# A change to a kernel

A Trainium2 kernel in raw Bass. Each change is traced through the code before it is run; then its result is given, and at the end why.

## The inputs

From the reference program:

~~~python
kernel_name = 'mk_gnn_ffn_d1_gnn_r8_8d9202'
~~~

The reference program's inputs, by name, type and shape:

~~~text
x: float32 [6250, 256]
src: int32 [206250]
dst: int32 [206250]
L0_gnn_W: float32 [256, 256]
L0_gnn_b: float32 [256]
L0_gnn_prelu_a: float32 [256]
L0_ffn_Wr: float32 [256, 8]
L0_ffn_br: float32 [8]
L0_ffn_W1: float32 [8, 256, 512]
L0_ffn_b1: float32 [8, 512]
L0_ffn_W2: float32 [8, 512, 256]
L0_ffn_b2: float32 [8, 256]
L0_ffn_gamma: float32 [256]
L0_ffn_beta: float32 [256]
~~~

## The kernel

This version passes the check below. Parts that the changes do not touch are left out, as marked.

~~~python
import itertools
from contextlib import ExitStack
import concourse.bass as bass
from concourse import mybir
ALU = mybir.AluOpType
ACT = mybir.ActivationFunctionType
AXX = mybir.AxisListType.X
F32 = mybir.dt.float32
F32R = mybir.dt.float32r
BF16 = mybir.dt.bfloat16
I32 = mybir.dt.int32
U32 = mybir.dt.uint32
ds = bass.ds
P = 128
# ... lines 15 to 17 left out
GN = 8
GROUPS = P // GN
CPG = 3
# ... lines 21 to 23 left out
STEPS = 4
SG = GROUPS // STEPS
SC = SG * CPG
PAIR = 2
HALF = 64
BOTH = HALF + ROWS
# ... lines 30 to 35 left out
GCH = 35
# ... lines 37 to 43 left out
def gnn_ffn_kernel(nc, a, out, E):
    x, src, dst, pairs = a["x"], a["src"], a["dst"], a["pairs"]
    N, D = out.shape
    NX, _, F = a["W1"].shape
    T = -(-N // P)
    REST = N - (T - 1) * P
    KD, KF = D // P, F // P
    COLS = edge_columns(E)
    EDGES = P * COLS
# ... lines 53 to 58 left out
    WIN_AT = [sum(hi - lo for lo, hi in WIN[:j]) * SG for j in range(CPG + 1)]
    HSTEPS = COLS // SC
    SEG = COLS // SEGS
    POS_BITS = SEG.bit_length()
    RSTEPS = SEGS * USED // SC
    NRANGE = COLS // RANGE
    BATCH = P * U
    MAXB = -(-EDGES // BATCH) + 1
    BIG = float(EDGES)
    CAP = float(-(-N * CAPACITY_FACTOR // NX))
    GT = 3
    NG = (T - 1) // GT
    HELD, FIRST, SQUARED, FIX_FROM, EARLY = 24, 12, 22, 22, 16
    FIX_ENDS = [min(HELD, max(0, t + 1 - FIX_FROM)) for t in range(T)]
    ROOT_AT, KEY_AT = 13, 7
    SPLIT = HELD + 3
    HOT_AT, COUNT_AT = SPLIT + 1, SPLIT + 6
# ... lines 76 to 82 stand in the diff
    GATHERED = sorted(d for first in GFIRST for d in range(first, T - 3, GCYCLE))
    FROM = 2
    DENSE = [d for d in range(T) if d not in GATHERED]
    ND, NGATH, ITEMS = len(DENSE), len(GATHERED), GCH + 1
    NP = (ND + 1) // 2
    def even_runs(cols):
        at = 0
        while at < len(cols):
            n = 1
            while at + n < len(cols) and cols[at + n] - cols[at + n - 1] == cols[min(at + 1, len(cols) - 1)] - cols[at]:
                n += 1
            yield at, n, cols[at], cols[at + 1] - cols[at] if n > 1 else 1
            at += n
    def picks(cols, every):
        for r in range(every):
            for at, n, col, step in even_runs(cols[r::every]):
                first = r + at * every
# ... lines 100 to 105 left out
    LAST = (ND - 1) % 2
    assert DENSE[ND - 3:] == [T - 3, T - 2, T - 1] and NGATH % len(GFIRST) == 0 and ROWS <= HALF
    def items(i, s):
        lo = FROM
        for m, d in enumerate(GATHERED):
            hi = DENSE.index(d + 1) + 1
            q, n = (i - lo) * STEPS + s, (hi - lo) * STEPS - 1
# ... lines 113 to 117 left out
        m, lo, hi = items(i, s)
        return [m * GCH + j for j in range(lo, hi) if j < GCH]
    def followers(i, s):
        return [n + RING for n in chunks(i, s) if n + RING < NGATH * GCH] if i < ND else []
    assert T % 4 == 1 and T == NG * GT + 1 and NG % 2 == 0
    assert T * P << POS_BITS < 1 << 24 and COLS % SEGS == 0 and SEG <= 256 and SEGS * USED % SC == 0
    assert HSTEPS % 2 == 0 and STEPS % 2 == 0 and KEYS <= 512 and MID <= 256
# ... lines 125 to 127 left out
    with ExitStack() as ctx:
        def sb(name, shape, dt=F32):
            return ctx.enter_context(nc.sbuf_tensor(name, shape, dt))
        def sem(name):
            return ctx.enter_context(nc.semaphore(name))
# ... lines 133 to 140 left out
        dinv = sb("dinv", [P, T])
        eps = sb("eps", [P, 1])
        neg_half = sb("neg_half", [P, 1])
        bias_bc = sb("bias_bc", [P, D])
# ... lines 145 to 171 left out
        hot_win = [[hot_key[:, k, WIN_AT[j]:WIN_AT[j + 1]].rearrange("p (b n c) -> p b n c", b=SG // PAIR, c=PAIR) for j in range(CPG)] for k in range(2)]
# ... lines 173 to 188 left out
        agg = sb("agg", [P, D])
        neg = sb("neg", [P, D])
# ... lines 191 to 198 left out
        TAB_AT = ADJ_AT + 2 * P * T * WORD
        REGION_END = TAB_AT + T * 2 * D * WORD
        W1_AT = ADJ_AT - EARLY_W1 * KD * F * WORD
        assert (NX - EARLY_W1) * KD * F <= P * T and LAST == 1
# ... lines 203 to 205 left out
        def tenants(at, end=REGION_END):
            place_at = [at]
# ... lines 208 to 221 left out
        W = room("W", [P, KD, D + 1])
        below = room("below", [P, NCUT, 2 * HALF])
        before = room("before", [T, NCUT, T])
# ... lines 225 to 240 left out
        tab = tenants(TAB_AT)("tab", [P, T, 2 * D], F32R)
        room = tenants(ADJ_AT)
        adj = [room(f"adj{k}", [P, P * T], F32R) for k in range(2)]
# ... lines 244 to 262 left out
        high = room("high", [P, COLS], BF16)
# ... lines 264 to 299 left out
        bank_pairs = [ctx.enter_context(nc.psum_tensor(f"banks{i}", [P, 2, 512], F32)) for i in range(4)]
        banks = [bank_pairs[i // 2][:, i % 2, :] for i in range(8)]
        h_ps, turn_ps, deg = banks[0:2], banks[2:4], banks[4]
        cum_ps, off_ps, flag_ps = banks[5], banks[6], banks[7]
        adj_ps, acc, zsum, rt_ps = banks[0:SG], banks[4:6], banks[6], banks[7]
        first_ps = banks[4:7]
        acc_row = banks[6]
        edge_ps = banks[7][:, 0:2 * BOTH]
        lim_ps = banks[0:2]
        table_ps = [banks[2][0:1, 128 * k:128 * k + T] for k in range(3)]
        zt_ps, h1_ps, y_ps = banks[0:2], banks[2:6], banks[6:8]
# ... lines 311 to 354 left out
        lo_made = sem("lo_made")
        h_kept = sem("h_kept")
        list_in = [sem(f"list_in{k}") for k in range(2)]
        own_dst_made = sem("own_dst_made")
        hot_row_made = sem("hot_row_made")
        row_in = [sem(f"row_in{u}") for u in range(RING)]
        row_used = sem("row_used")
        tile_by_sp = [sem(f"tile_by_sp{k}") for k in range(2)]
        x1_by_sp = [sem(f"x1_by_sp{k}") for k in range(2)]
        raw_in = [sem(f"raw_in{k}") for k in range(2)]
        raw_free = sem("raw_free")
        decoded = sem("decoded")
        edges_turned = sem("edges_turned")
        turned_kept = sem("turned_kept")
        hot_ready = sem("hot_ready")
        bank_ready = sem("bank_ready")
# ... lines 371 to 376 stand in the diff
        tile_in = [sem(f"tile_in{k}") for k in range(2)]
        x1_stored = [sem(f"x1_stored{k}") for k in range(2)]
        x1_out = sem("x1_out")
        zacc_clear = sem("zacc_clear")
        zsum_done = sem("zsum_done")
        g_dst_in = sem("g_dst_in")
        g_consts = sem("g_consts")
        g_pro = sem("g_pro")
        h_stored = sem("h_stored")
        lim_turned = sem("lim_turned")
        table_made = sem("table_made")
        table_ready = sem("table_ready")
        src_in = [sem(f"src_in{h}") for h in range(len(PARTS))]
        dst_in = sem("dst_in")
        dst_free = sem("dst_free")
        rows_in = [sem(f"rows_in{u}") for u in range(U)]
# ... lines 393 to 442 left out
        def sums_free(eng, d):
            eng.wait_ge(epi, d * EPI + (2 * EPI + 2))
        def tile(buf, t):
            return buf[:, ds(t, 1), :].rearrange("p o d -> p (o d)")
        def high_part(t):
            return tab[:, t, 0:D]
        def low_part(t):
            return tab[:, t, D:2 * D]
# ... lines 451 to 461 left out
        def block_edges(eng, d):
            return (eng.value_load(table[0:1, 0, ds(d, 1)], min_val=0, max_val=EDGES),
                    eng.value_load(table[0:1, 1, ds(d, 1)], min_val=1, max_val=MAXB),
                    eng.value_load(table[0:1, 2, ds(d, 1)], min_val=0, max_val=MAXB * T))
        def x1_group(g, n):
            return x1_dram[ds(g * (GT * P), n * P), :].rearrange("(t p) d -> p t d", p=P)
# ... lines 468 to 470 left out
        def first_layer(e, cols):
            return W1a[:, ds(e, 1), :, cols].rearrange("p o k f -> p (o k) f")
        def load_W2(eng, k):
            eng.wait_ge(rt, ROUTE_IX)
            e = chosen(eng, k)
            eng.dma_start(b2e[:, k, :], a["b2"][ds(e, 1), :].to_broadcast([P, D])).then_inc(b2_in[k], 16)
            eng.dma_start(W2e[:, k, :, :], a["W2"][ds(e, 1), :, :].rearrange("e (k p) d -> p (e k) d", p=P)).then_inc(w2_in[k], 16)
        @block.sync
        def _(sp):
            sp.sem_inc(res_free, 2)
            sp.dma_start(dst_all[:, 0:COLS], dst[0:EDGES].rearrange("(p c) -> p c", p=P)).then_inc(edges_in, 16)
            with nc.allow_non_contiguous_dma(reason="the edge after each partition's last, once"):
# ... lines 483 to 488 left out
            for buf, name in ((bias_bc, "b"), (slope_bc, "prelu_a")):
# ... lines 490 to 494 left out
            def load_list(m):
                at = sp.value_load(list_starts[0:1, m:m + 1], min_val=0, max_val=2 * EDGES)
                sp.dma_start(lists[:, m % 2, :, :], pairs.rearrange("e s -> (e s)")[ds(at, 2 * P * GCH)].rearrange("(p c s) -> p c s", c=GCH, s=2)).then_inc(list_in[m % 2], 16)
            with sp.If(is_dense(sp)):
                for d in range(2):
                    sp.dma_start(xin[:, d, :], x[d * P:(d + 1) * P, :]).then_inc(tile_by_sp[d], 16)
                for lo, hi in TABLE_PARTS:
# ... lines 502 to 505 left out
                    sp.dma_start(h_table[lo * P:hi * P, :].rearrange("(t p) d -> p t d", p=P), tab[:, lo:hi, :].bitcast(F32)).then_inc(h_kept, 16)
# ... lines 507 to 510 left out
                for d in range(T):
                    sp.wait_ge(epi, d * EPI + (2 * EPI + 5))
# ... lines 513 to 526 left out
            with sp.Else():
# ... lines 528 to 530 left out
                sp.dma_start(h_table.rearrange("(t p) d -> p t d", p=P), tab[:, :, :].bitcast(F32)).then_inc(h_stored, 16)
                sp.wait_ge(table_ready, 1)
                with sp.Fori(0, T) as d:
                    start, n, first = block_edges(sp, d)
                    with sp.Fori(0, n) as j:
                        b = first + j
                        at = nc.s_assert_within(start + j * BATCH, 0, EDGES, skip_runtime_bounds_check_because="a block's last batch starts before its last edge")
                        def edges(t, lo, hi):
                            return t[ds(at, BATCH)].rearrange("(p u) -> p u", u=U)[:, lo:hi]
# ... lines 540 to 546 left out
            def store(t, kk, n):
                sp.wait_ge(done, t * 2 + (2 * GT * 2 + 2))
                sp.dma_start(out[ds(t * P, n), :], res[0:n, kk, :]).then_inc(res_stored[kk], 16)
# ... lines 550 to 564 left out
        def _(pool):
# ... lines 566 to 597 left out
            def load_tile(d, k):
                g.dma_start(xin[:, k, :], x[ds(d * P, P), :]).then_inc(tile_in[k], 16)
# ... lines 600 to 602 left out
            def store_x1(d, k):
                hold(pool, epi, d * EPI + (2 * EPI + 5))
                g.dma_start(x1_dram[ds(d * P, P), :], x1[:, k, :]).then_inc(x1_stored[k], 16)
# ... lines 606 to 614 left out
            with pool.If(is_dense(pool)):
# ... lines 616 to 636 left out
                def ends(i):
                    for n in followers(i, STEPS - 1):
                        gather(n)
                    if i % 2 and i + 5 < ND:
                        load_edges((i + 5) // 2)
                    for s in range(STEPS - 1):
# ... lines 643 to 650 left out
                for i in range(ND):
# ... lines 652 to 658 left out
                pool.wait_ge(acc_ready, T - 1)
                load_W1(EARLY_W1, NX)
            with pool.Else():
# ... lines 662 to 683 left out
                pool.wait_ge(acc_ready, T)
# ... lines 685 to 687 left out
            def power(t):
                hold(pool, norm, t * NORM + 3 * NORM)
                g.tensor_tensor(rstdf[:, ds(t, 1)], vare[:, ds(t, 1)], neg_half[:, :], ALU.pow).then_inc(pow_ready, 1)
# ... lines 691 to 711 left out
        def _(dve):
# ... lines 713 to 720 left out
            dve.sem_inc(epi, 2 * EPI)
# ... lines 722 to 741 left out
            step(v.scalar_tensor_tensor(out=mark[1][:, :], in0=dst_all[:, 0:COLS], scalar=float(1 << POS_BITS), in1=position[:, :],
                                        op0=ALU.mult, op1=ALU.add))
            dve.wait_ge(w_mean, 1)
            for k in range(KD):
                v.scalar_tensor_tensor(out=W[:, k, 1:D + 1], in0=cum_ps[:, 0:D], scalar=-1.0 / D, in1=W[:, k, 1:D + 1],
                                       op0=ALU.mult, op1=ALU.add).then_inc(w_centred, 1)
            dve.wait_ge(rise_made, 1)
            settled()
            step(v.scalar_tensor_tensor(out=mark[0][:, :], in0=rise[:, :], scalar=0.0, in1=mark[1][:, :], op0=ALU.is_gt, op1=ALU.mult))
# ... lines 751 to 757 left out
            v.tensor_scalar(over_run[:, :], runs[:, :, USED], 0.0, None, ALU.is_gt, ALU.add, accum_out=overfull[:, :]).then_inc(found, 1)
# ... lines 759 to 780 left out
            with dve.If(by_runs(dve)):
                for c in range(RSTEPS):
# ... lines 783 to 791 left out
                    v.tensor_tensor(hot_run[k], hot_run[k], by_pair(2), ALU.mult).then_inc(ones_ready, 1)
                    if c:
                        x_stats(dve_tiles[c - 1:c])
            with dve.Else():
                pro[0] = among
                x_stats(dve_tiles[0:RSTEPS - 1])
                def degree_step(c, k):
                    dve.wait_ge(counted, c + 1)
                    one_hot(hot_src[:, k, :, :], iota_src[:, :, :], low7[:, ds(c * SC, SC)]).then_inc(ones_ready, 1)
                    one_hot(hot_blk[k], iota_src[:, 0:T, :], high[:, ds(c * SC, SC)]).then_inc(ones_ready, 1)
# ... lines 802 to 805 left out
                v.tensor_copy(high[:, :], high_i[:, :]).then_inc(gen_hist, 1)
# ... lines 807 to 810 left out
            at = RSTEPS - 1
# ... lines 812 to 814 left out
            x_stats(dve_tiles[at:at + 2])
            settled()
            step(v.tensor_scalar(row_key[:, :], row_g[:, :], float(-KEYS), float(-MID), ALU.mult, ALU.add))
# ... lines 818 to 822 left out
            v.tensor_scalar(deg_loop[:, :], deg_sb[:, :], 1.0, None, ALU.add).then_inc(deg_kept, 1)
            def root_of(lo, hi):
                v.scalar_tensor_tensor(out=scale[:, lo:hi], in0=xmv[:, lo:hi, 1], scalar=LN_EPS, in1=deg_loop[:, lo:hi],
                                       op0=ALU.add, op1=ALU.mult).then_inc(root_in, 1)
# ... lines 827 to 829 left out
            x_stats(dve_tiles[at + 2:at + 3])
# ... lines 831 to 833 left out
            v.scalar_tensor_tensor(out=first_key[:, :], in0=block_key[:, :], scalar=float(P * T), in1=row_key[:, :].to_broadcast([BOTH, NP]),
                                   op0=ALU.mult, op1=ALU.add).then_inc(decoded, 1)
            x_stats(dve_tiles[at + 3:at + 7])
# ... lines 837 to 839 left out
            step(v.scalar_tensor_tensor(out=later[:, 0, :], in0=cut[:, 0, :], scalar=float(P), in1=cut[:, 2, :], op0=ALU.add, op1=ALU.min))
# ... lines 841 to 845 left out
            step(v.scalar_tensor_tensor(out=later[:, 1, :], in0=later[:, 0, :], scalar=float(P), in1=cut[:, 4, :], op0=ALU.add, op1=ALU.min))
# ... lines 847 to 850 left out
            v.tensor_scalar(width[:, :, :], width[:, :, :], float(P), None, ALU.is_gt, ALU.add, accum_out=lost[:, :]).then_inc(lost_made, 1)
            v.tensor_scalar(wide_block[:, :], wide_block[:, :], float(P * GCH), None, ALU.is_gt, ALU.add, accum_out=over_wide[:, :]).then_inc(lost_made, 1)
            step(v.tensor_scalar(pick[:, 0, :], cut[:, 0, :], row_is[:, 0:1], None, ALU.mult))
            settled()
            step(v.scalar_tensor_tensor(out=pick[:, 1, :], in0=later[:, 0, :], scalar=row_is[:, 1:2], in1=pick[:, 0, :], op0=ALU.mult, op1=ALU.add))
            settled()
            step(v.scalar_tensor_tensor(out=pick[:, 0, :], in0=later[:, 1, :], scalar=row_is[:, 2:3], in1=pick[:, 1, :], op0=ALU.mult, op1=ALU.add))
            settled()
            for lo, hi, cols in HALVES:
                for slots, blocks in cols:
                    v.tensor_scalar(starts[lo:hi, slots], pick[lo:hi, 0, blocks], 2.0, None, ALU.mult).then_inc(starts_ready, 1)
            for slots, blocks in LISTED:
                v.tensor_scalar(list_starts[:, slots], pick[0:1, 0, blocks], 2.0, None, ALU.mult).then_inc(starts_ready, 1)
            dve.wait_ge(root_made, 2)
            v.reciprocal(dinv[:, :], sd[:, :]).then_inc(scale_ready, 1)
            v.reciprocal(scale[:, 0:FIRST], sd1[:, 0:FIRST]).then_inc(scale_ready, 1)
            x_stats(dve_tiles[at + 7:at + 9])
            dve.wait_ge(flag_made, 1)
            v.tensor_copy(flag[:, :], flag_ps[0:1, 0:1]).then_inc(flag_ready, 1)
            x_stats(dve_tiles[at + 9:])
# ... lines 871 to 879 left out
            def low_of(t):
                dve.wait_ge(hi_made, t - HELD + 1)
                v.scalar_tensor_tensor(out=low_part(t), in0=h_ps[t % 2][:, 1:D + 1], scalar=scale[:, t:t + 1],
                                       in1=high_part(t).bitcast(F32), op0=ALU.mult, op1=ALU.subtract).then_inc(lo_made, 1)
            def fix_low(t):
                dve.wait_ge(hi_fixed, t + 1)
                v.scalar_tensor_tensor(out=low_part(t), in0=unscaled(t), scalar=scale[:, t:t + 1],
                                       in1=high_part(t).bitcast(F32), op0=ALU.mult, op1=ALU.subtract).then_inc(lo_fixed, 1)
            def last_tiles(between):
                lows = FIX_ENDS[HELD - 3]
                for t in range(lows):
                    fix_low(t)
                for t in range(HELD, T):
                    low_of(t)
                    if t in between:
                        between[t]()
                    for u in range(FIX_ENDS[t - 3], FIX_ENDS[t - 2]):
                        fix_low(u)
# ... lines 898 to 910 stand in the diff
                v.scalar_tensor_tensor(out=neg[:, :], in0=agg[:, :], scalar=0.0, in1=slope_bc[:, :], op0=ALU.min, op1=ALU.mult).then_inc(epi, 1)
                dve.wait_ge(epi, e + 3)
                v.scalar_tensor_tensor(out=agg[:, :], in0=agg[:, :], scalar=0.0, in1=neg[:, :], op0=ALU.max, op1=ALU.add).then_inc(epi, 1)
            def x1_stats(d, k, alone):
                e = d * EPI + 2 * EPI
                dve.wait_ge(epi, e + 4)
                if alone:
                    dve.wait_ge(tile_in[k], d * 16 + 16)
                    dve.wait_ge(x1_out, d + 2)
                else:
                    landed, value = tile_landed(d)
                    dve.wait_ge(landed, value)
                    if d >= 2:
                        landed, value = x1_landed(d - 2)
                        dve.wait_ge(landed, value)
                v.tensor_tensor(x1[:, k, :], xin[:, k, :], agg[:, :], ALU.add).then_inc(epi, 1)
                hold(dve, epi, e + 5)
                v.bn_stats(stats[:, :], x1[:, k, :]).then_inc(epi, 1)
                hold(dve, epi, e + 6)
                v.bn_aggr(mvb[:, :], stats[:, :]).then_inc(epi, 1)
            dve.wait_ge(zacc_clear, 1)
            def x1_norm(d, k, n=P):
                hold(dve, sd2_made, d * 2 + 2)
                v.reciprocal(rstd[:, ds(d, 1)], sd[:, 0:1]).then_inc(epi, 1)
                hold(dve, epi, d * EPI + 3 * EPI)
                dve.wait_ge(zsum_done, d + 2)
                v.scalar_tensor_tensor(out=zacc[0:n, :], in0=x1[0:n, k, :], scalar=rstd[0:n, ds(d, 1)], in1=zacc[0:n, :],
                                       op0=ALU.mult, op1=ALU.add).then_inc(zsum_done, 1)
            def shifts(lo, hi, means):
                dve.wait_ge(epi, (hi + 2) * EPI)
                v.scalar_tensor_tensor(out=shift[:, lo:hi], in0=means, scalar=-1.0, in1=rstd[:, lo:hi], op0=ALU.mult, op1=ALU.mult).then_inc(shift_ready, 1)
            def shift_total():
                dve.wait_ge(shift_ready, 1)
                v.tensor_reduce(shift_sum[:, :], shift[:, 0:T - 1], AXX, ALU.add).then_inc(shift_ready, 1)
            with dve.If(is_dense(dve)):
                def decode(q):
# ... lines 947 to 952 left out
                    v.scalar_tensor_tensor(out=place_row[:, :], in0=blk_i[:, :], scalar=float(-P), in1=source, op0=ALU.mult, op1=ALU.add).then_inc(decoded, 1)
                    v.scalar_tensor_tensor(out=wide[:, :], in0=target, scalar=float(T), in1=blk_i[:, :], op0=ALU.mult, op1=ALU.add).then_inc(decoded, 1)
                    dve.wait_ge(decoded, q * 4 + 4)
                    dve.sem_inc(raw_free, 1)
                    v.tensor_scalar(key_row[:, :], wide[:, :], first_key[:, q:q + 1], float(MID), ALU.add, ALU.min).then_inc(decoded, 1)
                def add_loop(i):
                    dve.wait_ge(bank_kept, i * (STEPS * SG) + (STEPS * SG + SG))
                    own = adj[i % 2][:, DENSE[i] * P:(DENSE[i] + 1) * P]
                    v.tensor_tensor(own, own.bitcast(F32), ident[:, :], ALU.add).then_inc(loop_added, 1)
                def rows_turned(b, v_):
                    at = b % 2 * HALF
                    return turned[:, b // 2 % 2, v_, at:at + ROWS]
                def source_rows(b, s):
# ... lines 966 to 968 left out
                    dve.wait_ge(bank_ready, b * (STEPS * SG) + (s + 1) * SG)
                    v.tensor_tensor(hot_src[:, kk, :, :].rearrange("p n (j c) -> p n j c", j=CPG), iota_src[:, :, :].rearrange("p n (j c) -> p n j c", j=CPG),
                                    rows_turned(b, 0).rearrange("p (o j g) -> p o j g", o=1, j=CPG)[:, :, :, s * SG:(s + 1) * SG].to_broadcast([P, P, CPG, SG]),
                                    ALU.is_equal).then_inc(hot_ready, 1)
                def key_rows(b, s, j):
                    lo, hi = WIN[j]
                    at = j * GROUPS + s * SG
                    shape = [P, SG // PAIR, hi - lo, PAIR]
                    v.tensor_tensor(hot_win[s % 2][j], iota_key[:, lo:hi, :].rearrange("p (o n) c -> p o n c", o=1).to_broadcast(shape),
                                    rows_turned(b, 1)[:, at:at + SG].rearrange("p (b o c) -> p b o c", o=1, c=PAIR).to_broadcast(shape),
# ... lines 979 to 983 left out
                def own_nodes(i):
                    for s in range(STEPS):
                        m, lo, hi = items(i, s)
                        if lo == 0 and hi:
# ... lines 988 to 990 left out
                            v.tensor_scalar(own_dst[:, :], lists[:, m % 2, :, 1], -1.0, float(P * GATHERED[m]), ALU.mult, ALU.add).then_inc(own_dst_made, 1)
                def rows_of(b):
# ... lines 993 to 996 left out
                    if b % 2 and b + 1 < ND:
# ... lines 998 to 1001 left out
                    if beside:
                        x1_sum(d - 1, acc_row)
# ... lines 1004 to 1008 left out
                    elif b > 1:
                        x1_sum(d, acc[k])
                    hot_step(b, 3)
                    if beside:
                        x1_norm(d - 1, (d - 1) % 2)
                        x1_sum(d, acc[k])
# ... lines 1015 to 1020 left out
                for s in range(STEPS):
                    at = HOT_AT + s * (1 + CPG)
                    between[at] = lambda s=s: source_rows(0, s)
                    for j in range(CPG):
                        between[at + 1 + j] = lambda s=s, j=j: key_rows(0, s, j)
                last_tiles(between)
                v.tensor_copy(ident_r[:, :], ident[:, :]).then_inc(consts, 1)
                for b in range(1, ND):
                    rows_of(b)
            with dve.Else():
# ... lines 1031 to 1052 left out
                gstep(v.scalar_tensor_tensor(out=hit[:, :, :], in0=cand[:, :, :], scalar=float(1 - P), in1=hit[:, :, :], op0=ALU.is_ge, op1=ALU.mult))
                gsettled()
                gstep(v.scalar_tensor_tensor(out=cand[:, :, :], in0=over_blocks(gpos), scalar=-BIG, in1=hit[:, :, :], op0=ALU.add, op1=ALU.mult))
# ... lines 1056 to 1058 left out
                gstep(v.scalar_tensor_tensor(out=cand[:, :, :], in0=over_blocks(gpos), scalar=float(RANGE), in1=hit[:, :, :], op0=ALU.add, op1=ALU.mult))
# ... lines 1060 to 1066 left out
                gstep(v.scalar_tensor_tensor(out=span[:, 0:1], in0=span[:, 0:1], scalar=BIG, in1=span[:, 1:2], op0=ALU.add, op1=ALU.min))
# ... lines 1068 to 1070 left out
                gstep(v.tensor_scalar(over[:, :], batch_starts[:, :], span[:, 2:3], None, ALU.is_lt, ALU.add, accum_out=span[:, 3:4]))
# ... lines 1072 to 1079 left out
                def gathered_block(d, nodes):
                    _, n, first = block_edges(dve, d)
                    with dve.Fori(0, n) as j:
# ... lines 1083 to 1085 left out
                        v.tensor_scalar(dst_loc[:, :], dst_ix[:, :], block_node[:, ds(d, 1)], None, ALU.subtract).then_inc(loc_ready, 1)
# ... lines 1087 to 1089 left out
                            dve.wait_ge(slot_free, b * U + (u + 1))
                            v.tensor_scalar(onehot[:, u, :], iota[:, :], dst_loc[:, u:u + 1], None, ALU.is_equal).then_inc(onehot_ready, 1)
                    x1_sum(d, acc[0])
                    x1_stats(d, 0, 1)
                    x1_norm(d, 0, nodes)
                with dve.Fori(0, T - 1) as d:
                    gathered_block(d, P)
                gathered_block(T - 1, REST)
                shifts(0, T - 1, mean[:, 0:T - 1])
                shift_total()
                shifts(T - 1, T, mean[:, T - 1:T])
            with dve.If(is_dense(dve)):
                x1_norm(T - 3, (T - 3) % 2)
                x1_sum(T - 2, acc[1 - LAST])
                x1_stats(T - 2, (T - 2) % 2, 0)
                add_loop(ND - 1)
# ... lines 1106 to 1112 stand in the diff
                shifts(T - 1, T, mvb[:, 0:1])
            rs = [0]
            def rstep(ins):
                rs[0] += 1
                ins.then_inc(rt, 1)
            def rsettled():
                dve.wait_ge(rt, rs[0])
            def row(i, n=NX):
                return route[0:1, i, 0:n]
            def cell(i):
                return route[0:1, 8, i:i + 1]
            def low_z(g, k, n, q):
                dve.wait_ge(zh_kept, g * KD + (KD + q + 1))
                v.tensor_tensor(zTl[:, k, q, 0:n], zt_ps[q][:, 0:n], zTh[:, k, q, 0:n].bitcast(F32), ALU.subtract).then_inc(zl_kept, 1)
            def split_z(g, k, n):
                for q in range(KD):
# ... lines 1129 to 1135 left out
            rstep(v.tensor_scalar(zmean[:, :], zsum[:, 0:KD], 1.0 / N, None, ALU.mult))
            dve.wait_ge(rt_pe, 1)
            rstep(v.scalar_tensor_tensor(out=row(0), in0=rt_ps[0:1, 0:NX], scalar=-1.0, in1=br[:, :], op0=ALU.mult, op1=ALU.subtract))
# ... lines 1139 to 1145 left out
            rstep(v.tensor_scalar(row(2), row(10), cell(2), float(N), ALU.mult, ALU.mult))
            rstep(v.tensor_scalar(row(1), row(10), cell(2), None, ALU.mult))
# ... lines 1148 to 1150 left out
            rstep(v.tensor_scalar(row(4), row(3), CAP, 1.0, ALU.mult, ALU.min))
            rsettled()
            rstep(v.scalar_tensor_tensor(out=row(5), in0=row(1), scalar=-1.0, in1=row(4), op0=ALU.mult, op1=ALU.mult))
# ... lines 1154 to 1165 left out
            rstep(v.tensor_scalar(row(9, TOP_K), row(7, TOP_K), cell(5), -1.0, ALU.mult, ALU.mult))
# ... lines 1167 to 1172 left out
            rstep(v.tensor_scalar(row(11, TOP_K), row(10, TOP_K), cell(7), None, ALU.mult))
            assert rs[0] == ROUTE_W
            dve.wait_ge(b1_turned, 1)
            for k, e in enumerate((e0, e1)):
                v.tensor_copy(b1e[:, k, :], zsum[:, ds(e * KF + P, KF)]).then_inc(b1_ready, 1)
# ... lines 1178 to 1186 left out
            def prepare(g, k, n):
                dve.wait_ge(done, g * (2 * GT) + 2 * GT)
                dve.wait_ge(z_made, g * GT + n)
                v.tensor_tensor(zb[:, k, 0:n, :], zf[:, k, 0:n, :], bc(b2w, n), ALU.add).then_inc(prep, 1)
                v.tensor_tensor(x1b[:, k, 0:n, :], x1f[:, k, 0:n, :], bc(beta_bc, n), ALU.add).then_inc(prep, 1)
            def out_stats(g, k, m, halves=2):
# ... lines 1193 to 1198 left out
                v.tensor_tensor(pre[:, m, :], y[:, 0:D], zb[:, k, m, :], ALU.add).then_inc(norm, 3 - halves)
                if halves == 2:
                    hold(dve, norm, e + 1)
                    v.tensor_tensor(pre[:, m, :], y[:, D:2 * D], pre[:, m, :], ALU.add).then_inc(norm, 1)
# ... lines 1203 to 1207 left out
                v.tensor_scalar(vare[:, ds(t, 1)], mvf[:, m, 1:2], LN_EPS, None, ALU.add).then_inc(norm, 1)
            def out_centre(g, k, m):
                v.scalar_tensor_tensor(out=pre[:, m, :], in0=pre[:, m, :], scalar=mvf[:, m, 0:1], in1=gamma_bc[:, :],
                                       op0=ALU.subtract, op1=ALU.mult).then_inc(done, 1)
            def out_scale(g, k, m):
# ... lines 1213 to 1217 left out
                v.scalar_tensor_tensor(out=res[:, (k * GT + m) % 2, :], in0=pre[:, m, :], scalar=rstdf[:, ds(t, 1)], in1=x1b[:, k, m, :],
                                       op0=ALU.mult, op1=ALU.add).then_inc(done, 1)
# ... lines 1220 to 1232 left out
            v.tensor_tensor(x1b[:, 0, :, :], x1f[:, 0, :, :], bc(beta_bc, GT), ALU.add).then_inc(x1b_first, 1)
# ... lines 1234 to 1242 left out
            rstep(v.tensor_scalar(b2w[:, :], b2e[:, 0, :], wts[:, 0:1], None, ALU.mult))
            rsettled()
            rstep(v.scalar_tensor_tensor(out=b2w[:, :], in0=b2e[:, 1, :], scalar=wts[:, 1:2], in1=b2w[:, :],
                                         op0=ALU.mult, op1=ALU.add))
            assert rs[0] == ROUTE_B2
            split_g(0, 0, GT * P, range(2, CF))
            for k in range(TOP_K):
                dve.wait_ge(w_split, 2 * TOP_K + k + 1)
                rstep(v.scalar_tensor_tensor(out=W2l[:, k, :, :], in0=W2e[:, k, :, :], scalar=wts[:, k:k + 1],
                                             in1=W2h[:, k, :, :].bitcast(F32), op0=ALU.mult, op1=ALU.subtract))
# ... lines 1253 to 1255 left out
            v.tensor_tensor(zb[:, 0, :, :], zf[:, 0, :, :], bc(b2w, GT), ALU.add).then_inc(prep, PREP)
# ... lines 1257 to 1271 left out
            out_stats(NG, 0, 0, halves=1)
# ... lines 1273 to 1275 left out
        def _(act):
            s = nc.scalar
            act.sem_inc(bank_kept, SG)
# ... lines 1279 to 1296 left out
            def square(t):
                act.wait_ge(y_kept, t + 1)
                s.activation(agg[:, :], xs[:, t, :], ACT.Square, scale=1.0 / ROOT, bias=y_tab[:, t, D - 1:D],
# ... lines 1300 to 1331 left out
            def deviation(d):
                act.wait_ge(epi, d * EPI + (2 * EPI + 7))
                s.copy(mean[:, ds(d, 1)], mvb[:, 0:1]).then_inc(sd2_made, 1)
                s.activation(sd[:, 0:1], mvb[:, 1:2], ACT.Sqrt, bias=eps[:, :]).then_inc(sd2_made, 1)
            def normalise_again(g, k, n, loaded, first=0):
# ... lines 1337 to 1339 left out
                for m in range(first, n):
                    t = g * GT + m
                    s.activation(zf[:, k, m, :], x1f[:, k, m, :], ACT.Identity, scale=rstd[:, ds(t, 1)], bias=shift[:, ds(t, 1)]).then_inc(z_made, 1)
# ... lines 1343 to 1351 left out
            with act.If(is_dense(act)):
# ... lines 1353 to 1355 left out
                def keep_counts(b, k, s_):
                    for j in range(SG // 2):
                        act.wait_ge(bank_ready, b * (STEPS * SG) + (s_ * SG + 2 * j + 2 + 2 * SG))
                        at = (s_ * SG + 2 * j) * GN
                        s.copy(adj[k][:, :].rearrange("p (q n) -> p q n", n=P)[:, :, at:at + 2 * GN].rearrange("p q (b n) -> p q b n", b=2),
                               bank_pairs[j][:, :, 0:KEYS].rearrange("p b (n q) -> p q b n", q=T)).then_inc(bank_kept, 2)
                def keep_first(i):
                    act.wait_ge(bank_ready, i + 1 + 2 * SG)
                    s.copy(adj[0][:, :].rearrange("p (q n) -> p q n", n=P)[:, :, i * GN:(i + 1) * GN],
                           first_ps[i % 3][:, 0:KEYS].rearrange("p (n q) -> p q n", q=T)).then_inc(bank_kept, 1)
                def hot_rows(i, s_):
                    made = chunks(i, s_) if i < ND else []
# ... lines 1368 to 1381 left out
                def counts(b):
# ... lines 1383 to 1387 left out
                    for s_ in range(STEPS):
                        keep_counts(b, k, s_)
                        if s_ == 1 and b % 2 and b + 1 < ND:
# ... lines 1391 to 1393 left out
                        hot_rows(b - 1 + (s_ + 1) // STEPS, (s_ + 1) % STEPS)
# ... lines 1395 to 1397 left out
                for b in range(1, ND):
# ... lines 1399 to 1402 left out
                act.wait_ge(epi, (T - 1) * EPI + (2 * EPI + 7))
# ... lines 1404 to 1454 left out
        def _(pe):
            mm = nc.tensor.matmul
            pe.sem_inc(counted, 2)
            pe.sem_inc(bank_ready, 2 * SG)
# ... lines 1459 to 1464 left out
            for q in range(KD):
                last = mm(cum_ps[:, 0:D], ones[:, :], W[:, q, 1:D + 1], start=(q == 0), stop=(q == KD - 1))
            last.then_inc(w_mean, 1)
            def turn_x(t):
# ... lines 1469 to 1473 left out
                for q in range(KD):
                    last = nc.tensor.transpose(turn_ps[t % 2][:, q * P:(q + 1) * P], xs[:, t, q * P:(q + 1) * P], ident[:, :])
                last.then_inc(x_turned, 1)
            def make_h(t):
# ... lines 1478 to 1482 left out
                for q in range(KD):
                    last = mm(h_ps[t % 2][:, 0:D + 1], xT[t % 4][:, q * P:(q + 1) * P], W[:, q, :], start=(q == 0), stop=(q == KD - 1))
                last.then_inc(h_made, 1)
# ... lines 1486 to 1496 left out
            mm(flag_ps[0:1, 8:9], unsorted[:, :], ones[:, 0:1], start=True, stop=False)
            mm(flag_ps[0:1, 8:9], overfull[:, :], ones[:, 0:1], start=False, stop=True).then_inc(runs_checked, 1)
            tiles(5, 7)
            with pe.If(by_runs(pe)):
                for c in range(RSTEPS):
                    k = c % 2
                    pe.wait_ge(ones_ready, c * 2 + 2)
                    for q in range(SC):
                        last = mm(deg[:, 0:T], hot_src[:, k, :, q], hot_run[k][:, q // PAIR, :, q % PAIR],
                                  start=(c == 0 and q == 0), stop=True, skip_group_check=True)
                    last.then_inc(counted, 1)
# ... lines 1508 to 1510 left out
            with pe.Else():
                pe.wait_ge(consts, N_CONSTS)
                mm(deg[:, 0:T], zero[:, :], zero[:, 0:T], start=True, stop=True)
                def count(c, k):
                    pe.wait_ge(ones_ready, c * 2 + 2)
                    for q in range(SC):
                        last = mm(deg[:, 0:T], hot_src[:, k, :, q], hot_blk[k][:, :, q], start=False, stop=True, skip_group_check=True)
                    last.then_inc(counted, 1)
# ... lines 1519 to 1524 left out
            at = 6 + RSTEPS
            pe.wait_ge(consts, N_CONSTS)
            pe.wait_ge(deg_kept, 1)
            mm(cum_ps[0:T, 0:BOTH], deg_sb[:, :], ones[:, 0:BOTH], start=True, stop=True).then_inc(cum_made, 1)
            tiles(at, at + 1)
            pe.wait_ge(total_kept, 1)
            mm(off_ps[0:BOTH, 0:NCUT * T], total[:, :], before[:, :, :].rearrange("p i t -> p (i t)"), start=True, stop=True)
            for i in range(NCUT):
                last = mm(off_ps[0:BOTH, i * T:(i + 1) * T], below[:, i, 0:BOTH], deg_sb[:, :], start=False, stop=True, skip_group_check=True)
            last.then_inc(off_made, 1)
            tiles(at + 1, at + 4)
            pe.wait_ge(lost_made, 2)
            mm(flag_ps[0:1, 0:1], unsorted[:, :], ones[:, 0:1], start=True, stop=False)
            mm(flag_ps[0:1, 0:1], over_wide[:, :], ones[0:1, 0:1], start=False, stop=False)
            mm(flag_ps[0:1, 0:1], lost[0:ROWS, :], ones[0:ROWS, 0:1], start=False, stop=True).then_inc(flag_made, 1)
            tiles(at + 4, SPLIT)
            pe.wait_ge(weights_in, N_WEIGHTS)
            def logits():
                pe.wait_ge(rt, 1)
                for q in range(KD):
                    last = mm(rt_ps[0:1, 0:NX], zmean[:, q:q + 1], Wr[:, q, :], start=(q == 0), stop=(q == KD - 1))
                last.then_inc(rt_pe, 1)
            def zacc_sums():
                mm(zsum[:, 0:KD], ones[:, :], shift_sum[:, :].to_broadcast([P, KD]), start=True, stop=True, skip_group_check=True)
                for q in range(KD):
                    mm(zsum[:, q:q + 1], zacc[:, q * P:(q + 1) * P], ones[:, 0:1], start=False, stop=True, skip_group_check=True)
            def last_shift():
                pe.wait_ge(shift_ready, 3)
                mm(zsum[:, 0:KD], ones[0:REST, :], shift[0:REST, T - 1:T].to_broadcast([REST, KD]), start=False, stop=True, skip_group_check=True).then_inc(zsum_ready, 1)
            def stay_warm(n):
                for _ in range(n):
                    mm(banks[2][:, :], hot_src[:, 0, :, 0], hot_key[:, 0, 0:512], start=True, stop=True)
            def turn_z(g, k, n):
# ... lines 1558 to 1560 left out
                for m in range(n):
                    for q in range(KD):
                        last = nc.tensor.transpose(zt_ps[q][:, m * P:(m + 1) * P], zf[:, k, m, q * P:(q + 1) * P], ident[:, :])
                last.then_inc(z_turned, 1)
# ... lines 1565 to 1568 left out
            with pe.If(is_dense(pe)):
                def turn_edges(q):
# ... lines 1571 to 1573 left out
                    for i, row in enumerate((place_row, key_row)):
                        last = mm(edge_ps[:, i * BOTH:(i + 1) * BOTH], row[:, :], order[:, :], start=True, stop=True)
                    last.then_inc(edges_turned, 1)
                def count_edges(b, s):
                    kk = s % 2
                    pe.wait_ge(hot_ready, b * ((1 + CPG) * STEPS) + (1 + CPG) * (s + 1))
                    for g in range(SG):
                        pe.wait_ge(bank_kept, b * (STEPS * SG) + (s * SG + g + 1))
                        for j, (lo, hi) in enumerate(WIN):
                            last = mm(adj_ps[g][:, lo:hi], hot_src[:, kk, :, j * SG + g], hot_win[kk][j][:, g // PAIR, :, g % PAIR],
                                      start=(j == 0), stop=True, skip_group_check=True)
                        last.then_inc(bank_ready, 1)
                def count_first(i):
                    s, g = i // SG, i % SG
                    pe.wait_ge(hot_ready, (1 + CPG) * (s + 1))
                    if i > 2:
                        pe.wait_ge(bank_kept, SG + i - 2)
                    for j, (lo, hi) in enumerate(WIN):
                        last = mm(first_ps[i % 3][:, lo:hi], hot_src[:, s % 2, :, j * SG + g], hot_win[s % 2][j][:, g // PAIR, :, g % PAIR],
                                  start=(j == 0), stop=True, skip_group_check=True)
                    last.then_inc(bank_ready, 1)
                def add_rows(i, lo, hi):
                    k, d = i % 2, DENSE[i]
                    order_of = [q for q in range(T) if q != d] + [d]
                    for at in range(lo, hi):
# ... lines 1599 to 1605 stand in the diff
                def add_gathered(i, s):
                    m, lo, hi = items(i, s)
                    for j in range(lo, hi):
                        n = m * GCH + j
                        if j == 0 and m == 0:
                            pe.wait_ge(consts, N_CONSTS + 1)
                        if j == 0 and m:
                            sums_free(pe, GATHERED[m - 1])
                        if j < GCH:
                            pe.wait_ge(hot_row_made, n + 1)
                            pe.wait_ge(row_in[n % RING], n // RING * 16 + 16)
                            mm(acc_row[:, :], hot_row[:, n % RING, :], row[:, n % RING, :], start=(j == 0), stop=False, skip_group_check=True).then_inc(row_used, 1)
                        else:
                            mm(acc_row[:, :], ident_r[:, :], tab[:, GATHERED[m], :], start=False, stop=True, skip_group_check=True).then_inc(acc_ready, 1)
                def window(i):
                    for s in range(STEPS):
                        if i and i + 1 < ND:
                            count_edges(i + 1, s)
                        if s == 1 and i and i % 2 == 0 and i + 2 < ND:
                            turn_edges((i + 2) // 2)
                        if s == 0:
                            pe.wait_ge(bank_kept, i * (STEPS * SG) + (STEPS * SG + SG))
# ... lines 1628 to 1630 left out
                        add_rows(i, cuts[s], cuts[s + 1])
                        if i == 0:
                            count_edges(1, s)
                            if s == 1:
                                turn_edges(1)
                turn_edges(0)
                for t in range(SPLIT, T):
                    tiles(t, t + 1)
                    if t >= COUNT_AT:
                        count_first(t - COUNT_AT)
                tab_made(pe)
                pe.wait_ge(bank_kept, SG + GROUPS)
                for i in range(ND):
                    window(i)
                turn_z(0, 0, GT)
                stay_warm(WARM[0])
# ... lines 1647 to 1659 stand in the diff
                pe.wait_ge(consts, N_CONSTS + 1)
                pe.wait_ge(g_pro, G_LIM)
                for k in range(2):
                    last = nc.tensor.transpose(lim_ps[k][0:T, 0:P], lim[:, k, :], ident[:, :])
                last.then_inc(lim_turned, 1)
                pe.wait_ge(g_pro, G_SPAN)
                for k, (col, mat) in enumerate(((0, ident[0:T, 0:T]), (3, ident[0:T, 0:T]), (3, before[:, 0, :]))):
                    last = mm(table_ps[k], span[:, col:col + 1], mat, start=True, stop=True)
                last.then_inc(table_made, 1)
                pe.wait_ge(table_ready, 1)
                with pe.Fori(0, T) as d:
                    _, n, first = block_edges(pe, d)
                    pe.wait_ge(epi, d * EPI + EPI + 2)
                    mm(acc[0][:, :], ident_r[:, :], tile(tab, d), start=True, stop=True)
                    with pe.Fori(0, n) as j:
                        b = first + j
                        for u in range(U):
                            pe.wait_ge(onehot_ready, b * U + (u + 1 + U))
                            pe.wait_ge(rows_in[u], (b + 1) * 16)
                            mm(acc[0][:, :], onehot[:, u, :], rows[:, u, :], start=False, stop=True, skip_group_check=True).then_inc(slot_free, 1)
                    pe.wait_ge(slot_free, (first + n + 1) * U)
                    pe.sem_inc(acc_ready, 1)
# ... lines 1682 to 1688 left out
            def hidden(g, k, n, between=None):
                pe.wait_ge(zl_kept, g * KD + 2 * KD)
                for e in range(TOP_K):
                    if e and between:
                        between()
                    for f in range(KF):
# ... lines 1695 to 1700 left out
                        for i, (w, z, q) in enumerate(terms):
                            if opens and i == 2 * KD:
                                pe.wait_ge(rt, LOW_W1[e] + half)
                            last = mm(h1_ps[c % 4][:, 0:n], w[:, e, q, f * P:(f + 1) * P], z[:, k, q, 0:n],
                                      start=(i == 0), stop=(i == len(terms) - 1))
                        last.then_inc(h1_made, 1)
            def output(g, k, n, between=None, halves=2):
                pe.wait_ge(rt, ROUTE_END)
                pe.wait_ge(gl_made, g * CF + (CF + GF))
                for m in range(n):
# ... lines 1711 to 1714 left out
                    for c in range(CF):
                        if halves == 2:
                            mm(y[:, 0:2 * D], gh[:, k, c, m * P:(m + 1) * P], W2s[:, c // KF, c % KF, :, :].rearrange("p h d -> p (h d)"),
                               start=(c == 0), stop=False, skip_group_check=True)
                        else:
                            mm(y[:, 0:D], gh[:, k, c, m * P:(m + 1) * P], W2h[:, c // KF, c % KF, :], start=(c == 0), stop=False, skip_group_check=True)
                            mm(y[:, 0:D], gh[:, k, c, m * P:(m + 1) * P], W2l[:, c // KF, c % KF, :], start=False, stop=False, skip_group_check=True)
                        last = mm(y[:, 0:D], gl[:, k, c, m * P:(m + 1) * P], W2h[:, c // KF, c % KF, :],
                                  start=False, stop=(c == CF - 1), skip_group_check=True)
                    last.then_inc(y_made, 1)
            def share_weights():
                pe.wait_ge(rt, ROUTE_W)
                mm(rt_ps[:, 64:64 + TOP_K], ones[0:1, :], route[0:1, 11, 0:TOP_K], start=True, stop=True).then_inc(rt_pe, 1)
# ... lines 1728 to 1740 left out
            output(NG, 0, 1, halves=1)
# ... lines 1742 to 1770 left out
~~~

## The check

Each version is built for the chip and then run in the instruction-level simulator with its race detector on. The run must end, and the outputs must be finite and agree with the reference within bounds. A version can fail by a data race, a semaphore race, a deadlock, NaN or inf, wrong values, a read of memory that it has not written, or a refusal by the build. The simulator fills memory that was never written with NaN and refuses most reads of bytes that still belong to an earlier tile. The race detector takes semaphore waits and drains, with what follows from them, as order. Queue order serves between TensorE's matmuls and transposes, except in the row-tile case below; on another engine it does not order a compute instruction's write after an earlier compute instruction's read, whatever the distance. It also counts as data races, when nothing orders them, two engines on one PSUM bank and 32-partition quadrant, reads included; two matmuls from different row tiles of one tiling mode into one bank and quadrant; and two Pool instructions in which different Q7 cores both read or both write the same 16 partitions, the cores being counted from each operand's start partition. A wait on an engine's compute instruction covers its earlier compute instructions. Most reads of SBUF or PSUM bytes last written under another tensor's name are refused, padding included.

## Change 1, to the kernel above

~~~diff
--- before.py
+++ after.py
@@ -76,7 +76,7 @@
     assert COUNT_AT + GROUPS == T
     assert FIX_ENDS[-1] == HELD and FIX_ENDS[HELD - 1] < FIRST
     ROOT = float(D) ** 0.5
-    WARM = (9, 5)
+    WARM = (9, 3, 1, 4, 5)
     CF = TOP_K * KF
     GF = 4
     EARLY_W1 = 2
@@ -371,6 +371,7 @@
         bank_kept = sem("bank_kept")
         loop_added = sem("loop_added")
         acc_ready = sem("acc_ready")
+        low_summed = sem("low_summed")
         epi = sem("epi")
         sd2_made = sem("sd2_made")
         squared = sem("squared")
@@ -898,13 +899,18 @@
                 for u in range(FIX_ENDS[T - 3], HELD):
                     fix_low(u)
                 dve.wait_ge(weights_in, N_WEIGHTS)
-            def x1_sum(d, sums):
+            def x1_sum(d, sums, halves=False):
                 e = d * EPI + 2 * EPI
                 dve.wait_ge(epi, e)
-                dve.wait_ge(acc_ready, d + 1)
+                if halves:
+                    dve.wait_ge(low_summed, 1)
+                else:
+                    dve.wait_ge(acc_ready, d + 1)
                 v.scalar_tensor_tensor(out=neg[:, :], in0=sums[:, D:2 * D], scalar=dinv[:, ds(d, 1)], in1=bias_bc[:, :],
                                        op0=ALU.mult, op1=ALU.add).then_inc(epi, 1)
                 dve.wait_ge(epi, e + 1)
+                if halves:
+                    dve.wait_ge(acc_ready, d + 1)
                 v.scalar_tensor_tensor(out=agg[:, :], in0=sums[:, 0:D], scalar=dinv[:, ds(d, 1)], in1=neg[:, :],
                                        op0=ALU.mult, op1=ALU.add).then_inc(epi, 1)
                 dve.wait_ge(epi, e + 2)
@@ -1106,7 +1112,7 @@
                 x1_norm(T - 2, (T - 2) % 2)
                 shifts(0, T - 1, mean[:, 0:T - 1])
                 shift_total()
-                x1_sum(T - 1, acc[LAST])
+                x1_sum(T - 1, acc[LAST], halves=True)
                 x1_stats(T - 1, (T - 1) % 2, 0)
                 dve.wait_ge(sd2_made, (T - 1) * 2 + 1)
                 v.reciprocal(rstd[:, T - 1:T], sd[:, 0:1]).then_inc(epi, 1)
@@ -1599,7 +1605,15 @@
                         q = order_of[at]
                         if q == d:
                             pe.wait_ge(loop_added, i + 1)
+                        if i == ND - 1 and hi == T:
+                            last = mm(acc[k][:, D:2 * D], adj[k][:, q * P:(q + 1) * P], tab[:, q, D:2 * D], start=False, stop=(at == T - 1), skip_group_check=True)
+                            continue
                         last = mm(acc[k][:, :], adj[k][:, q * P:(q + 1) * P], tab[:, q, :], start=(at == 0), stop=(at == T - 1), skip_group_check=True)
+                    if i == ND - 1 and hi == T:
+                        last.then_inc(low_summed, 1)
+                        for at in range(lo, hi):
+                            q = order_of[at]
+                            last = mm(acc[k][:, 0:D], adj[k][:, q * P:(q + 1) * P], tab[:, q, 0:D], start=False, stop=(at == T - 1), skip_group_check=True)
                     if hi == T:
                         last.then_inc(acc_ready, 1)
                 cuts = [T * s // STEPS for s in range(STEPS + 1)]
@@ -1647,13 +1661,16 @@
                 pe.wait_ge(zsum_done, T + 1)
                 pe.wait_ge(shift_ready, 2)
                 zacc_sums()
+                stay_warm(WARM[1])
                 pe.wait_ge(epi, (T + 2) * EPI)
                 for q in range(KD):
                     mm(zsum[:, q:q + 1], x1[0:REST, (T - 1) % 2, q * P:(q + 1) * P], rstd[0:REST, T - 1:T], start=False, stop=True, skip_group_check=True)
                 last_shift()
+                stay_warm(WARM[2])
                 logits()
+                stay_warm(WARM[3])
                 last_turns()
-                stay_warm(WARM[1])
+                stay_warm(WARM[4])
             with pe.Else():
                 tiles(SPLIT, T)
                 tab_made(pe)
~~~

### Trace

1. The hunks, in order.
   - `WARM` grows from two entries to five. It counts `stay_warm` matmuls, which write `banks[2]`.
   - A new semaphore `low_summed` is made.
   - `x1_sum` gains `halves`. With it, the first read, `sums[:, D:2 * D]`, waits on `low_summed`, and the wait on `acc_ready` moves to just before the second read, `sums[:, 0:D]`.
   - The VectorE call for tile T-1 passes `halves=True` on `acc[LAST]`.
   - In `add_rows`, the last slice of the last dense block is split: matmuls into columns D:2D first, an increment of `low_summed`, then matmuls into columns 0:D.
   - Three more `stay_warm` calls stand in the PE tail, and the old call's index becomes 4.

2. Shapes and banks. `acc` is `banks[4:6]`, and each bank is `bank_pairs[i // 2][:, i % 2, :]`, with 512 fp32 columns. The unchanged matmul writes `acc[k][:, :]` from `tab[:, q, :]`, whose row is 2*D wide, so 2*D = 512 and D = 256. `LAST = (ND - 1) % 2`, and the code asserts `LAST == 1`, so `acc[LAST]` is `banks[5]`. At i = ND-1, `k = i % 2 = 1` names the same bank. One 512-column fp32 bank is 2 KiB, so columns 0:256 and 256:512 are the two halves of one physical bank on all 128 partitions.

3. Does the split sum still count every row? `cuts = [T * s // STEPS ...]`, with STEPS = 4. For s = 0, 1, 2 at i = ND-1, `hi < T`, so the whole-width matmul runs as before, with `start` at `at == 0`. For s = 3, lo = 3T // 4 and hi = T. The first loop adds columns 256:512 for each `at` and continues; the second adds 0:256 for the same `at`. All use `start=False` after the opening matmul. That opening matmul set the bits across all 512 columns, so both halves accumulate. The sums equal the former ones.

4. Is the own-block row ready in both loops? `order_of` ends with d. The first loop meets `if q == d: pe.wait_ge(loop_added, i + 1)` at at = T-1, before the matmul that uses it. The second loop repeats q = d with no wait of its own, but it is later on the same queue, behind that wait. The operand order is covered.

5. Semaphore counts. `low_summed` is incremented once, on the last half-low matmul of s = 3 at i = ND-1, and is waited for at 1 by a single caller. `acc_ready` still gets one increment, on the last high-half matmul, since `last` is rebound in the second loop. Its count of T at `dve.wait_ge(acc_ready, d + 1)` with d = T-1 is unchanged. No added wait points back: PE's second loop needs nothing from VectorE, so no cycle appears.

6. What does VectorE do between the two waits? For d = T-1 it waits on `epi` at e, then on `low_summed >= 1`, then issues

   `v.scalar_tensor_tensor(out=neg[:, :], in0=sums[:, D:2 * D], ...)`

   which reads `banks[5]` columns 256:512 on partitions 0-127. The `acc_ready` wait comes only after `epi` reaches e + 1, which is this instruction's own increment.

7. What does PE do in that time? Directly after `last.then_inc(low_summed, 1)` comes `for at in range(lo, hi)`, with

   `last = mm(acc[k][:, 0:D], ...)`

   There is no wait between. About T/4 matmuls write `banks[5]` columns 0:256 on the same partitions. They are issued without any signal that VectorE has finished its read, and VectorE's read does not wait for them either. Could another edge order the pair? Before `x1_sum(T - 1, ...)`, VectorE runs `add_loop(ND - 1)`, `x1_norm(T - 2, ...)`, `shifts` and `shift_total`.
   - `add_loop` signals PE by `loop_added`, and PE consumes that before its last low-half matmul, which is earlier than the read in question.
   - `x1_norm(T - 2)` follows from block T-2's sums, which are signalled in an earlier window, so it implies nothing about the last high-half matmuls.
   - PE's waits on `zsum_done` and `shift_ready`, and its wait for `epi` at `(T + 2) * EPI`, stand after the window.

   So no edge runs from the high-half matmuls to the read, or from the read to those matmuls.

8. Do disjoint columns save the access? The Trainium skill's PSUM page states that TensorE writing and VectorE reading one bank in the same 32-partition quadrant collide whether or not the bytes coincide; the guard must be by bank and quadrant. All four quadrants of `banks[5]` are common here. The check counts this as a data race, reads included. In the former code the read stood after `acc_ready`, the increment of the last matmul of the block, and that wait closed it. Moving it past the first read removed the closing edge.

9. The remaining places. `stay_warm` writes `banks[2]` from `hot_src[:, 0, :, 0]` and `hot_key[:, 0, 0:512]`. The existing `stay_warm(WARM[0])` and the later call already bracket the new calls on the same queue. In the printed part of that span the other users on PE are `zsum` in `banks[6]` and `rt_ps` in `banks[7]`, and `h1_ps` uses come later. What `last_turns` writes is left out. Queue order serves between these TensorE matmuls, and nothing printed has another engine reading `banks[2]` between them.

10. The second read, `sums[:, 0:D]`, stands behind `acc_ready >= T`, so it follows the last high-half matmul and is clean. `neg` and `agg` keep their `epi` waits.

11. Weighing. The values, counts and progress hold. The one fault is the VectorE read of `banks[5]` columns 256:512 beside the unordered PE writes to columns 0:256 of that bank. It is missing an order on every schedule, since the dense path runs this code once whenever it is taken. The forecast is a data race by PSUM bank conflict, reported before any output is compared.

Verdict before the run: it fails with a data race (chance of passing: 4 in 100).

### Result

The version failed with a data race.

~~~text
PsumBankConflict: PSUM bank conflict (core 0): DVE READ(banks2) and the earlier PE WRITE(banks2) both use PSUM bank 5, partitions 0-31, and nothing orders them: the earlier instruction is PE instruction #4428 and engine DVE is only synchronized with PE instructions through #4415.
Prior Instruction I-14934 :  PE Matmult out=[dt.float32@banks2_set+512:[[1024, 128], [1, 256]]] in=[dt.float32r@tab_72_set+24576:[[25088, 128], [1, 256]], dt.float32r@adj1_74_set+6144:[[6272, 128], [1, 128]]] start_tensor_calc=False stop_tensor_calc=True tile_size=(128, 128) tile_position=(0, 0)  update:S[acc_ready]++1
Current Instruction I-4920 : DVE TensorScalarPtr wait:S[low_summed]>=1 out=[dt.float32@neg_set:[[256, 128], [1, 256]]] in=[dt.float32@banks2_set+768:[[1024, 128], [1, 256]], dt.float32@dinv_set+48:[[49, 128], [1, 1]], dt.float32@bias_bc_set:[[256, 128], [1, 256]]] op0=AluOpType.mult reverse0=False op1=AluOpType.add reverse1=False apply_transpose=False is_tensor_scalar_addr=False is_scalar_tensor_tensor=True is_tensor_tensor_scan=False negate_second_output=False  update:S[epi]++1
~~~

## Trying a fix

Steps 6 to 8 found this fault: I-4920, released by `low_summed`, reads bank 5 at `banks2_set+768`, while I-14934, PE #4428 and beyond DVE's known #4415, writes `banks2_set+512` there. Here, where the read and the writes share all four quadrants, overlap needs separate banks; `adj_ps[SG - 1]` is idle throughout the last window, once its `bank_kept` wait has passed.

~~~diff
--- before.py
+++ after.py
@@ -907,5 +907,6 @@
                 else:
                     dve.wait_ge(acc_ready, d + 1)
-                v.scalar_tensor_tensor(out=neg[:, :], in0=sums[:, D:2 * D], scalar=dinv[:, ds(d, 1)], in1=bias_bc[:, :],
+                low_sums = adj_ps[SG - 1] if halves else sums
+                v.scalar_tensor_tensor(out=neg[:, :], in0=low_sums[:, D:2 * D], scalar=dinv[:, ds(d, 1)], in1=bias_bc[:, :],
                                        op0=ALU.mult, op1=ALU.add).then_inc(epi, 1)
                 dve.wait_ge(epi, e + 1)
@@ -1606,6 +1607,8 @@
                         if q == d:
                             pe.wait_ge(loop_added, i + 1)
-                        if i == ND - 1 and hi == T:
-                            last = mm(acc[k][:, D:2 * D], adj[k][:, q * P:(q + 1) * P], tab[:, q, D:2 * D], start=False, stop=(at == T - 1), skip_group_check=True)
+                        if i == ND - 1:
+                            last = mm(adj_ps[SG - 1][:, D:2 * D], adj[k][:, q * P:(q + 1) * P], tab[:, q, D:2 * D], start=(at == 0), stop=(at == T - 1), skip_group_check=True)
+                            if hi < T:
+                                last = mm(acc[k][:, 0:D], adj[k][:, q * P:(q + 1) * P], tab[:, q, 0:D], start=(at == 0), stop=False, skip_group_check=True)
                             continue
                         last = mm(acc[k][:, :], adj[k][:, q * P:(q + 1) * P], tab[:, q, :], start=(at == 0), stop=(at == T - 1), skip_group_check=True)
~~~

The early read now uses bank 3 after its last write, while PE finishes bank 5. Before the last window's sums, `bank_kept` covers every count copy from bank 3, and no `count_edges` follows. `turn_z` and `stay_warm` use banks 0 to 2; PE's later `epi` wait precedes `h1_ps`. Both halves open at `at == 0`, so sums and counts hold. The main risk is a left-out user of bank 3, or another fault hidden behind this one; neither looks likely. Chance of passing: 87 in 100.

The patched version passed the check.

The run confirms that the patched version passes; it was not run on a chip. The patch cures the fault: the early read and the last writes use different banks, and their overlap is kept. It gives up the full-width matmuls of the last block's first three slices, so 36 matmuls become 72. That `adj_ps[SG - 1]` "is idle throughout the last window", and that the `epi` wait precedes `h1_ps`, rested partly on left-out lines.

## Why change 1 failed

The deciding rule, from the check and the Trainium skill's PSUM page, goes by bank and 32-partition quadrant; disjoint columns do not help. Before change 1, the `acc_ready` wait stood ahead of both reads.

A chip would be harmed (not run): the skill page measured error 1004 and mostly wrong data for colliding readers, disjoint columns included, when the accesses overlap in time.

The trace in hindsight. Steps 6 to 8 decided it, and they hold. The result confirms bank 5 from step 2, and the "About T/4 matmuls" of step 7: 13 when T is 49. Its gap from #4415 to #4428 confirms that no other edge ordered the read against them.

Step 9 rested on left-out lines for what `last_turns` writes; the failing result leaves that open. The patched version keeps the new `stay_warm` calls as they were, and it passed the check.

To carry over. When a change signals a PSUM reader after part of a bank's sum is finished, check whether another engine still accesses any column of that bank and quadrant after the signal without waiting for the read; splitting by columns leaves the conflict, and a separate bank removes it.
